# A change to a kernel

A Trainium2 kernel in raw Bass. Each change is traced through the code before it is run; then its result is given, and at the end why.

## The inputs

From the reference program:

~~~python
kernel_name = 'mk_lm_tower_d1_tok_ids256_r4_2d59cb'
~~~

The reference program's inputs, by name, type and shape:

~~~text
x: int32 [8, 1024]
L0_tok_turns: float32 [50257, 4]
L0_tok_poly_coeffs: float32 [4, 5, 64]
L0_attn_Wq: float32 [64, 512]
L0_attn_bq: float32 [512]
L0_attn_Wk: float32 [64, 512]
L0_attn_bk: float32 [512]
L0_attn_Wv: float32 [64, 512]
L0_attn_bv: float32 [512]
L0_attn_Wo: float32 [512, 64]
L0_attn_bo: float32 [64]
L0_ffn_ln1_w: float32 [64]
L0_ffn_ln2_w: float32 [64]
L0_ffn_wq: float32 [64, 64]
L0_ffn_wk: float32 [32, 64]
L0_ffn_wv: float32 [32, 64]
L0_ffn_wo: float32 [64, 64]
L0_ffn_router_w: float32 [8, 64]
L0_ffn_w1: float32 [8, 170, 64]
L0_ffn_w2: float32 [8, 64, 170]
L0_ffn_w3: float32 [8, 170, 64]
~~~

## The kernel

This version passes the check below. Parts that the changes do not touch are left out, as marked.

~~~python
import math
from contextlib import ExitStack
import concourse.bass as bass
from concourse import mybir
ALU = mybir.AluOpType
ACT = mybir.ActivationFunctionType
AX = mybir.AxisListType.X
F32 = mybir.dt.float32
BF16 = mybir.dt.bfloat16
I32 = mybir.dt.int32
P = 128
B, S, D = 8, 1024, 64
NT = B * S // P
TB = S // P
VOCAB, TURNS, DEGS = 50257, 4, 5
H = 8
NHEADS = B * H
PHI = (1.0 + math.sqrt(5.0)) / 2.0
C1 = PHI * math.sqrt(2.0) * 51.85
C2 = math.pi / PHI
ROUND = 1.5 * 2.0 ** 23
QSCALE = 1618.0 / (8.0 * 3.0)
EXPSCALE = 3.0 / (1618.0 * PHI * PHI)
TURN = C1 / (2.0 * math.pi)
EPS = 1e-5
def wait(eng, s, v):
    if not isinstance(v, int) or v > 0:
        eng.wait_ge(s, v)
def held(eng, s, v):
    if not isinstance(v, int) or v > 0:
        eng.wait_ge(s, v)
        eng.nop(nofuse=True)
def embed(nc, ident, hres, xT_dram, wvo, ids, turns, coeffs, Wv, bv, Wo, bo):
    with ExitStack() as ctx:
        def sb(name, shape, dt=F32):
            return ctx.enter_context(nc.sbuf_tensor(name, shape, dt))
        def sem(name):
            return ctx.enter_context(nc.semaphore(name))
# ... lines 39 to 63 left out
        ps_a = ctx.enter_context(nc.psum_tensor("ps_a", [P, 2, 512], F32))
        ps_e = ctx.enter_context(nc.psum_tensor("ps_e", [P, 2, 512], F32))
        ps_x = ctx.enter_context(nc.psum_tensor("ps_x", [P, 2, 1024], F32))
# ... lines 67 to 77 left out
        def _(sp):
            sp.dma_start(ids_i[:], ids.rearrange("b (t p) -> (b t) p", p=P)).then_inc(ids_in, 16)
            sp.dma_start(wv1[0:D, :], Wv).then_inc(w_in, 16)
            sp.dma_start(wv1[D:D + 1, :], bv.rearrange("(a n) -> a n", a=1)).then_inc(w_in, 16)
            sp.dma_start(wo_h[:], Wo.rearrange("(h d) o -> d h o", d=D)).then_inc(w_in, 16)
            sp.dma_start(bo_all[:], bo.partition_broadcast(P)).then_inc(w_in, 16)
            sp.wait_ge(zeroed, 2)
            for j in range(4):
                sp.dma_start(coef4[32 * j:32 * j + TURNS * DEGS, j * D:(j + 1) * D],
                             coeffs.rearrange("t d o -> (t d) o")).then_inc(coef_in, 16)
            for b in range(B):
                sp.wait_ge(nT_sb, b + 1)
                sp.dma_start(xT_dram[:, b * S:(b + 1) * S], xT[:, b % 2, :]).then_inc(nT_out[b % 2], 16)
            for n in nT_out:
                sp.wait_ge(n, 16 * B // 2)
        @block.gpsimd
        def _(pool):
            nc.gpsimd.memset(coef4[:], 0.0).then_inc(zeroed, 1)
            nc.gpsimd.memset(pw[:], 0.0).then_inc(zeroed, 1)
            pool.wait_ge(idx_ok, 1)
            for t in range(NT):
                nc.gpsimd.indirect_dma_start(
                    out=base[:, t, :], out_offset=None, in_=turns[:, :],
                    in_offset=bass.IndirectOffsetOnAxis(ap=idx[:, t:t + 1], axis=0)).then_inc(got, 16)
        @block.scalar
        def _(act):
            act.wait_ge(got, 16 * NT)
            nc.scalar.activation(mag[:], base[:], ACT.Abs).then_inc(magn, 1)
            nc.scalar.activation(sgn[:], base[:], ACT.Sign).then_inc(magn, 1)
            for g in range(NT // 4):
                act.wait_ge(pT, g + 1)
                if g >= 2:
                    act.wait_ge(emb, g - 1)
                nc.scalar.activation(pwT[:, g % 2, :], ps_a[:, g % 2, 0:P], ACT.Copy).then_inc(pT_sb, 1)
            act.wait_ge(wT, 1)
            nc.scalar.activation(wvT[:, 0:4, :], ps_x[0:D, 0, 0:4 * (D + 1)].rearrange("p (h c) -> p h c", h=4),
                                 ACT.Copy).then_inc(wT_sb, 1)
            nc.scalar.activation(wvT[:, 4:8, :], ps_x[0:D, 1, 0:4 * (D + 1)].rearrange("p (h c) -> p h c", h=4),
                                 ACT.Copy).then_inc(wT_sb, 1)
            act.wait_ge(wm, 1)
            nc.scalar.activation(wvo[:], ps_a[0:D + 1, 0, :], ACT.Copy).then_inc(wm_sb, 1)
            act.wait_ge(ln, 3)
            nc.scalar.activation(sq[:], cen[:], ACT.Square).then_inc(sqd, 1)
            act.wait_ge(ln, 5)
            nc.scalar.activation(std[:], var[:], ACT.Sqrt).then_inc(rooted, 1)
            for b in range(B):
                act.wait_ge(nT, b + 1)
                if b >= 2:
                    act.wait_ge(nT_out[b % 2], 16 * (b // 2))
                nc.scalar.activation(xT[:, b % 2, :], ps_x[0:D, b % 2, :], ACT.Copy).then_inc(nT_sb, 1)
        @block.vector
        def _(dve):
            dve.wait_ge(ids_in, 16)
            nc.vector.tensor_copy(ids_f[:], ids_i[:]).then_inc(idf, 1)
            dve.wait_ge(idT, 1)
            nc.vector.tensor_copy(idx[:], ps_a[:, 0, 0:NT]).then_inc(idx_ok, 1)
            dve.wait_ge(magn, 2)
            nc.vector.tensor_scalar(rnd[:], mag[:], ROUND, -ROUND, ALU.add, ALU.add).then_inc(trunc, 1)
            dve.wait_ge(trunc, 1)
            nc.vector.tensor_tensor(over[:], rnd[:], mag[:], ALU.is_gt).then_inc(trunc, 1)
            dve.wait_ge(trunc, 2)
            nc.vector.tensor_tensor(rnd[:], rnd[:], over[:], ALU.subtract).then_inc(trunc, 1)
            dve.wait_ge(trunc, 3)
            dve.wait_ge(zeroed, 2)
            pv = pw[:, :, 0:TURNS * DEGS].rearrange("p n (t d) -> p n t d", d=DEGS)
            nc.vector.memset(pv[:, :, :, 0], 1.0).then_inc(pows, 1)
            nc.vector.tensor_tensor(pv[:, :, :, 1], rnd[:], sgn[:], ALU.mult).then_inc(pows, 1)
            dve.wait_ge(pows, 2)
            for d in range(2, DEGS):
                nc.vector.tensor_tensor(pv[:, :, :, d], pv[:, :, :, d - 1], pv[:, :, :, 1], ALU.mult).then_inc(pows, 1)
                dve.wait_ge(pows, d + 1)
            for e in range(NT // 8):
                dve.wait_ge(emb, 2 * e + 2)
                nc.vector.tensor_copy(hres[:, 8 * e:8 * e + 8, :],
                                      ps_e[:, e % 2, :].rearrange("p (t d) -> p t d", d=D)).then_inc(emb_sb, 1)
            dve.wait_ge(emb_sb, NT // 8)
            nc.vector.tensor_reduce(s1[:], hres[:], AX, ALU.add).then_inc(ln, 1)
            dve.wait_ge(ln, 1)
            nc.vector.tensor_scalar(mean[:], s1[:], 1.0 / D, None, ALU.mult).then_inc(ln, 1)
            dve.wait_ge(ln, 2)
            nc.vector.tensor_tensor(cen[:], hres[:], mean[:].unsqueeze(2).to_broadcast([P, NT, D]),
                                    ALU.subtract).then_inc(ln, 1)
            dve.wait_ge(w_in, 64)
            nc.vector.tensor_tensor(hres[:], hres[:], bo_all[:].unsqueeze(1).to_broadcast([P, NT, D]),
                                    ALU.add)
            dve.wait_ge(sqd, 1)
            nc.vector.tensor_reduce(s2[:], sq[:], AX, ALU.add).then_inc(ln, 1)
            dve.wait_ge(ln, 4)
            nc.vector.tensor_scalar(var[:], s2[:], 1.0 / D, EPS, ALU.mult, ALU.add).then_inc(ln, 1)
            dve.wait_ge(rooted, 1)
            nc.vector.reciprocal(rstd[:], std[:]).then_inc(ln, 1)
            dve.wait_ge(ln, 6)
            for b in range(B):
                if b >= 2:
                    dve.wait_ge(nT, b - 1)
                nc.vector.tensor_tensor(xn[:, b % 2], cen[:, TB * b:TB * b + TB, :],
                                        rstd[:, TB * b:TB * b + TB].unsqueeze(2).to_broadcast([P, TB, D]),
                                        ALU.mult).then_inc(normed, 1)
        @block.tensor
        def _(pe):
            pe.wait_ge(idf, 1)
            nc.tensor.transpose(ps_a[:, 0, 0:NT], ids_f[:], ident[0:NT, 0:NT]).then_inc(idT, 1)
            pe.wait_ge(w_in, 64)
            for h in range(H):
                mm = nc.tensor.transpose(ps_x[0:D, h // 4, (h % 4) * (D + 1):(h % 4 + 1) * (D + 1)],
                                         wv1[:, h * D:(h + 1) * D], ident[0:D + 1, 0:D + 1])
            mm.then_inc(wT, 1)
            pe.wait_ge(coef_in, 64)
            pe.wait_ge(pows, DEGS)
            pe.wait_ge(idx_ok, 1)
            for g in range(NT // 4):
                if g >= 2:
                    pe.wait_ge(pT_sb, g - 1)
                nc.tensor.transpose(ps_a[:, g % 2, 0:P], pw[:, 4 * g:4 * g + 4, :].rearrange("p t c -> p (t c)"),
                                    ident[:]).then_inc(pT, 1)
                pe.wait_ge(pT_sb, g + 1)
                if g >= 4:
                    pe.wait_ge(emb_sb, g // 2 - 1)
                o = (g % 2) * 4 * D
                nc.tensor.matmul(ps_e[:, (g // 2) % 2, o:o + 4 * D], pwT[:, g % 2, :], coef4[:],
                                 start=True, stop=True).then_inc(emb, 1)
            pe.wait_ge(wT_sb, 2)
            for h in range(H):
                mm = nc.tensor.matmul(ps_a[0:D + 1, 0, h * D:(h + 1) * D], wvT[:, h, :], wo_h[:, h, :],
                                      start=True, stop=True)
            mm.then_inc(wm, 1)
            for b in range(B):
                pe.wait_ge(normed, b + 1)
                if b >= 2:
                    pe.wait_ge(nT_sb, b - 1)
                for t in range(TB):
                    mm = nc.tensor.transpose(ps_x[0:D, b % 2, t * P:(t + 1) * P], xn[:, b % 2, t, :], ident[:])
                mm.then_inc(nT, 1)
def lattice(nc, ident, hres, xT_dram, wvo, Wq, bq, Wk, bk):
    RING = 8
    with ExitStack() as ctx:
        def sb(name, shape, dt=F32):
            return ctx.enter_context(nc.sbuf_tensor(name, shape, dt))
        def sem(name):
            return ctx.enter_context(nc.semaphore(name))
# ... lines 218 to 221 left out
        kT = sb("kT", [P, 2, S])
        vo = sb("vo", [P, TB, D])
        mag = sb("mag2", [P, 4, 512])
        wgt = sb("wgt", [P, 4, 512])
        att = sb("att", [P, 2, TB, S])
        nturn = sb("nturn", [P, TB, S], BF16)
        ag = sb("ag", [P, 2 * TB, 512])
        work = sb("work", [P, RING, 512])
        sinb = sb("sinb", [P, RING, 512])
        mx = sb("mx", [P, 2, 2 * TB])
        nb = sb("nb", [P, 2, TB])
        ssum = sb("ssum", [P, TB])
        rs = sb("rs", [P, TB])
        negI = sb("negI", [P, P], BF16)
        halfpi = sb("halfpi", [P, 1])
        banks = ctx.enter_context(nc.psum_tensor("banks", [P, 7, 512], F32))
        outp = ctx.enter_context(nc.psum_tensor("outp", [P, 512], F32))
        names = ("consts loadq loadv projd qk_sb vald v_sb qk mags rounded kept factor filtered bias expd "
                 "recip weights weights2 turned xpose squared gauss agd cosd acd nned sined tmul summed av outd").split()
        (consts, loadq, loadv, projd, qk_sb, vald, v_sb, qk, mags, rounded, kept, factor, filtered, bias,
         expd, recip, weights, weights2, turned, xpose, squared, gauss, agd, cosd, acd, nned, sined, tmul, summed,
         av, outd) = (sem("l_" + n) for n in names)
        NTILE = 2 * TB
        NX = 2 * NTILE
        STEPS = 44
        SCORE = [5, 7, 9, 11] + list(range(12, 24))
        ABS, RND, KEEP, FACT, FILT = (1, 1, 2, 2, 3)
        PROJ, VAL = 18, 25 + STEPS
        EXP = STEPS + 3
        GAUSS = STEPS + 12
        SINE = STEPS + 28
        AV = [SINE + 6 + 8 * k // 5 for k in range(NTILE)]
        OUT = AV[-1] + 1
        EV = 2
        PACE = 2
        TURNS = EXP + 3
        DVE_ROWS = (TB // 2 - 1, TB - 1)
        block = ctx.enter_context(nc.Block())
        def over_heads(eng, iteration):
            iteration(0, 0)
            iteration(1, 1)
            with eng.Fori(1, NHEADS // 2 - 1) as i:
                iteration(2 * i, 0)
                iteration(2 * i + 1, 1)
            for t in range(NHEADS - 2, NHEADS + 2):
                iteration(t, t % 2)
        def stages(t, par, s):
            for stage in (2, 1, 0):
                g = t - stage
                if not isinstance(g, int) or 0 <= g < NHEADS:
                    yield g, (par - stage) % 2, s + STEPS * stage
        def score_bank(n):
            return banks[:, n % 4]
        def gauss_bank(d):
            return banks[:, 4 + d % 3]
        def sine_bank(k):
            return banks[:, 3 + k % 4]
        @block.sync
        def _(sp):
            def tokens(t):
                return xT_dram[:, bass.ds((t // H) * S, S)]
            def load_q(t):
                wait(sp, projd, 2 * t)
                h = t % H
                sp.dma_start(xq[0:D, :], tokens(t)).then_inc(loadq, 16)
                sp.dma_start(wqk[0:D, 0:D], Wq[:, bass.ds(h * D, D)]).then_inc(loadq, 16)
                sp.dma_start(wqk[0:D, D:P], Wk[:, bass.ds(h * D, D)]).then_inc(loadq, 16)
                sp.dma_start(wqk[D:D + 1, 0:D], bq.rearrange("(a n) -> a n", a=1)[:, bass.ds(h * D, D)]).then_inc(loadq, 16)
                sp.dma_start(wqk[D:D + 1, D:P], bk.rearrange("(a n) -> a n", a=1)[:, bass.ds(h * D, D)]).then_inc(loadq, 16)
            def load_v(t):
                wait(sp, vald, t)
                sp.dma_start(xv[0:D, :], tokens(t)).then_inc(loadv, 16)
            load_q(0)
            load_q(1)
            load_v(0)
            with sp.Fori(2, NHEADS) as t:
                load_q(t)
                load_v(t - 1)
            load_v(NHEADS - 1)
        @block.gpsimd
        def _(pool):
            nc.gpsimd.memset(xq[D:D + 1, :], 1.0).then_inc(consts, 1)
            pool.wait_ge(consts, 1)
            nc.gpsimd.memset(xv[D:D + 1, :], 1.0).then_inc(consts, 1)
            pool.wait_ge(consts, 2)
            nc.gpsimd.memset(negI[:], 0.0).then_inc(consts, 1)
            pool.wait_ge(consts, 3)
            nc.gpsimd.affine_select(out=negI[:], in_=negI[:], compare_op=ALU.not_equal, fill=-1.0,
                                    base=0, pattern=[[-1, P]], channel_multiplier=1).then_inc(consts, 1)
            nc.gpsimd.memset(halfpi[:], math.pi / 2).then_inc(consts, 1)
            pool.wait_ge(consts, 5)
            nc.gpsimd.memset(qT[D:P], 0.0).then_inc(consts, 1)
            pool.wait_ge(consts, 6)
            nc.gpsimd.memset(kT[D:P], 0.0).then_inc(consts, 1)
            def iteration(t, par):
                for s in range(STEPS):
                    for g, p, a in stages(t, par, s):
                        k = a - SINE - 5
                        if 0 <= k < NTILE:
                            wait(pool, tmul, NTILE * g + k + 1)
                            nc.gpsimd.tensor_tensor(sinb[:, k % RING], sinb[:, k % RING], work[:, k % RING],
                                                    ALU.add).then_inc(summed, 1)
                        j = a - EXP - 1
                        if 0 <= j < TB and j not in DVE_ROWS:
                            held(pool, recip, TB * g + j + 1)
                            nc.gpsimd.tensor_scalar(att[:, p, j], att[:, p, j], rs[:, j:j + 1], TURN,
                                                    ALU.mult, ALU.mult).then_inc(weights, 1)
            over_heads(pool, iteration)
        @block.scalar
        def _(act):
            act.wait_ge(consts, 7)
            def projections(g, p, c):
                wait(act, projd, 2 * g + c + 1)
                if c == 0:
                    wait(act, qk, NTILE * (g - 1))
                cols = slice(c * 512, (c + 1) * 512)
                nc.scalar.activation(qT[0:D, p, cols], outp[0:D], ACT.Copy, scale=QSCALE).then_inc(qk_sb, 1)
                nc.scalar.activation(kT[0:D, p, cols], outp[D:P], ACT.Copy).then_inc(qk_sb, 1)
            projections(0, 0, 0)
            projections(0, 0, 1)
            def iteration(t, par):
                for s in range(STEPS):
                    for c in range(2):
                        if s == PROJ + EV + 2 * c and (not isinstance(t, int) or t + 1 < NHEADS):
                            projections(t + 1, 1 - par, c)
                    for g, p, a in stages(t, par, s):
                        if a == VAL + EV:
                            wait(act, vald, g + 1)
                            wait(act, av, NTILE * g)
                            nc.scalar.activation(vo[:], outp[:].rearrange("p (t d) -> p t d", d=D),
                                                 ACT.Copy, scale=1.0 / TURN).then_inc(v_sb, 1)
                        j = a - EXP
                        if 0 <= j < TB:
                            wait(act, bias, TB * g + j + 1)
                            nc.scalar.activation(att[:, p, j], att[:, p, j], ACT.Exp,
                                                 bias=nb[:, p, j:j + 1], scale=EXPSCALE,
                                                 accum_out=ssum[:, j:j + 1]).then_inc(expd, 1)
                        k = a - SINE - 1
                        if 0 <= k < NTILE:
                            wait(act, xpose, NX * g + NTILE + k + 1)
                            if k < RING:
                                wait(act, agd, NTILE * (g + 1) - RING + k + 1)
                            else:
                                wait(act, summed, NTILE * g + k - RING + 1)
                            nc.scalar.activation(work[:, k % RING], sine_bank(k), ACT.Sin,
                                                 bias=halfpi[:, 0:1], scale=-C2 / TURN).then_inc(cosd, 1)
                        k = a - SINE - 3
                        if 0 <= k < NTILE:
                            wait(act, nned, NTILE * g + k + 1)
                            wait(act, av, NTILE * g + k - RING + 1)
                            nc.scalar.activation(sinb[:, k % RING], sine_bank(k), ACT.Sin,
                                                 scale=2.0 * math.pi * (1.0 - 2.0 ** -22)).then_inc(sined, 1)
                    for g, p, a in stages(t, par, s):
                        d = a - GAUSS - 1
                        if 0 <= d < NTILE:
                            wait(act, xpose, NX * g + d + 1)
                            if d < RING:
                                wait(act, summed, NTILE * g - RING + d + 1)
                            else:
                                wait(act, agd, NTILE * g + d - RING + 1)
                            nc.scalar.activation(work[:, d % RING], gauss_bank(d), ACT.Square,
                                                 scale=1.0 / TURN).then_inc(squared, 1)
                    for g, p, a in stages(t, par, s):
                        if a - ABS in SCORE:
                            n = SCORE.index(a - ABS)
                            wait(act, qk, NTILE * g + n + 1)
                            wait(act, kept, NTILE * g + n - 3)
                            nc.scalar.activation(mag[:, n % 4], score_bank(n), ACT.Abs).then_inc(mags, 1)
                    for g, p, a in stages(t, par, s):
                        d = a - GAUSS - 1
                        if 0 <= d < NTILE:
                            wait(act, squared, NTILE * g + d + 1)
                            nc.scalar.activation(work[:, d % RING], work[:, d % RING], ACT.Exp,
                                                 scale=-1.0 / PHI).then_inc(gauss, 1)
            over_heads(act, iteration)
        @block.vector
        def _(dve):
            def iteration(t, par):
                for s in range(STEPS):
                    for g, p, a in stages(t, par, s):
                        k = a - SINE - 2
                        if 0 <= k < NTILE:
                            wait(dve, cosd, NTILE * g + k + 1)
                            nc.vector.tensor_tensor(work[:, k % RING], sine_bank(k), work[:, k % RING],
                                                    ALU.mult).then_inc(acd, 1)
# ... lines 407 to 411 left out
                        if a == OUT:
                            wait(dve, av, NTILE * (g + 1))
                            hv = hres[:, bass.ds((g // H) * TB, TB), :]
                            nc.vector.tensor_tensor(hv, outp[:].rearrange("p (t d) -> p t d", d=D), hv,
                                                    ALU.add).then_inc(outd, 1)
                        j = a - EXP - 1
                        if 0 <= j < TB:
                            wait(dve, expd, TB * g + j + 1)
                            nc.vector.reciprocal(rs[:, j:j + 1], ssum[:, j:j + 1]).then_inc(recip, 1)
                        if a - RND in SCORE:
                            n = SCORE.index(a - RND)
                            wait(dve, mags, NTILE * g + n + 1)
                            wait(dve, filtered, NTILE * g + n - 3)
                            nc.vector.tensor_scalar(wgt[:, n % 4], mag[:, n % 4], 1.0 / 6.0, ROUND,
                                                    ALU.add, ALU.add).then_inc(rounded, 1)
                        if a - KEEP in SCORE:
                            n = SCORE.index(a - KEEP)
                            wait(dve, rounded, NTILE * g + n + 1)
                            nc.vector.scalar_tensor_tensor(wgt[:, n % 4], wgt[:, n % 4], ROUND, mag[:, n % 4],
                                                           ALU.subtract, ALU.is_gt).then_inc(kept, 1)
                    for g, p, a in stages(t, par, s):
                        if a - FACT in SCORE:
                            n = SCORE.index(a - FACT)
                            wait(dve, kept, NTILE * g + n + 1)
                            nc.vector.tensor_scalar(wgt[:, n % 4], wgt[:, n % 4], PHI, None,
                                                    ALU.add).then_inc(factor, 1)
                        d = a - GAUSS - 2
                        if 0 <= d < NTILE:
                            wait(dve, gauss, NTILE * g + d + 1)
                            nc.vector.tensor_tensor(ag[:, d], gauss_bank(d), work[:, d % RING],
                                                    ALU.mult).then_inc(agd, 1)
                        j = a - EXP - 1
                        if j in DVE_ROWS:
                            wait(dve, recip, TB * g + j + 1)
                            nc.vector.tensor_scalar(att[:, p, j], att[:, p, j], rs[:, j:j + 1], TURN,
                                                    ALU.mult, ALU.mult).then_inc(weights2, 1)
                        j = a - TURNS
                        if 0 <= j < TB:
                            if j in DVE_ROWS:
                                wait(dve, weights2, 2 * g + j // 4 + 1)
                            else:
                                wait(dve, weights, (TB - 2) * g + j + 1 - j // 4)
                            wait(dve, nned, NTILE * g)
                            nc.vector.tensor_scalar(nturn[:, j], att[:, p, j], ROUND, -ROUND,
                                                    ALU.add, ALU.add).then_inc(turned, 1)
                    for g, p, a in stages(t, par, s):
                        if a - FILT in SCORE:
                            n = SCORE.index(a - FILT)
                            u, c = n // 2, n % 2
                            wait(dve, factor, NTILE * g + n + 1)
                            wait(dve, filtered, NTILE * g + n)
                            wait(dve, xpose, NX * (g - 1))
                            dve.nop(nofuse=True)
                            nc.vector.tensor_tensor_reduce(
                                att[:, p, u, c * 512:(c + 1) * 512], wgt[:, n % 4], score_bank(n), 1.0,
                                mx[:, p, n - 1:n] if c else -3.0e38, ALU.mult, ALU.max,
                                mx[:, p, n:n + 1]).then_inc(filtered, 1)
                        if a - FILT - 1 in SCORE and SCORE.index(a - FILT - 1) % 2 == 1:
                            n = SCORE.index(a - FILT - 1)
                            u = n // 2
                            wait(dve, filtered, NTILE * g + n + 1)
                            nc.vector.tensor_scalar(nb[:, p, u:u + 1], mx[:, p, n:n + 1], -EXPSCALE, None,
                                                    ALU.mult).then_inc(bias, 1)
            over_heads(dve, iteration)
        @block.tensor
        def _(pe):
            pe.wait_ge(consts, 7)
            def project(g, c):
                wait(pe, loadq, 80 * (g + 1))
                if c == 0:
                    wait(pe, outd, g - 2)
                else:
                    wait(pe, qk_sb, 4 * g + 2)
                nc.tensor.matmul(outp[:], wqk[:], xq[:, c * 512:(c + 1) * 512], start=True, stop=True).then_inc(projd, 1)
            project(0, 0)
            project(0, 1)
            def fill(g, p, bank, kt, half):
                wait(pe, weights, (TB - 2) * g + (TB // 2 - 1) * (half + 1))
                wait(pe, weights2, 2 * g + half + 1)
                for i in range(4):
                    mm = nc.tensor.matmul(bank[:, i * P:(i + 1) * P],
                                          att[:, p, 4 * half + i, kt * P:(kt + 1) * P], ident[:],
                                          is_transpose=True, start=(i == 0), stop=(i == 3), skip_group_check=True)
                mm.then_inc(xpose, 1)
            def iteration(t, par):
                for s in range(STEPS):
                    for g, p, a in stages(t, par, s):
                        k = a - SINE - 3
                        if 0 <= k < NTILE:
# ... lines 501 to 507 left out
                            mm.then_inc(nned, 1)
                        if a in SCORE:
                            n = SCORE.index(a)
                            if n < 2:
                                wait(pe, qk_sb, 4 * (g + 1))
# ... lines 513 to 538 left out
                        if a in AV:
                            k = AV.index(a)
                            wait(pe, summed, NTILE * g + k + 1)
                            if k == 0:
# ... lines 543 to 563 left out
NH, NKV, HD = 4, 2, 16
NE, HID = 8, 170
NC = -(-NE * HID // P)
PAIRS = [(e, j) for e in range(NE) for j in range(HID * e // P, (HID * (e + 1) - 1) // P + 1)]
LAG = 2
EPS_RMS = 1e-6
def causal(nc, ident, hres, x2, wqk4, wvT, woT, ln1, cosT, sinT):
    with ExitStack() as ctx:
        def sb(name, shape, dt=F32):
            return ctx.enter_context(nc.sbuf_tensor(name, shape, dt))
        UNITS = [(qt, h) for qt in range(TB) for h in range(NH)]
        NU = len(UNITS)
# ... lines 576 to 585 left out
        one = sb("c_one", [P, P], BF16)
# ... lines 587 to 602 left out
        sc = ctx.enter_context(nc.psum_tensor("c_sc", [P, 2, S], F32))
        pt = ctx.enter_context(nc.psum_tensor("c_pt", [P, 3, 512], F32))
        yp = ctx.enter_context(nc.psum_tensor("c_yp", [P, 512], F32))
        names = ("w_in consts wmul ln sqd rooted scaled xT xT_sb proj cosd sind roped pt_done pt_sb sc_done vd v_sb "
                 "maxed expd yd summed spread recip ynorm wo_add").split()
        (w_in, consts, wmul, ln, sqd, rooted, scaled, xT, xT_sb, proj, cosd, sind, roped, pt_done, pt_sb, sc_done,
         vd, v_sb, maxed, expd, yd, summed, spread, recip, ynorm, wo_add) = (ctx.enter_context(nc.semaphore("c_" + n)) for n in names)
        TURN_AT, APPLY_AT = 2, 3
        NORM_AT = APPLY_AT
        YT_AT, WO_AT = APPLY_AT + 2, APPLY_AT + 4
        PIECES = {9: "x", 13: "p0", 15: "p1", 17: "p2", 19: "p3", 21: "v"}
        SEQUENCE = [x for n in range(NU) for x in [n] + ([PIECES[n]] if n in PIECES else [])]
        SLOT = {kind: i % 2 for i, kind in enumerate(PIECES.values())}
        assert all(SEQUENCE.index(kind) % 2 == s for kind, s in SLOT.items()) and len(SEQUENCE) % 2 == 0
        def score_slot(n):
            return SEQUENCE.index(n) % 2
        def parts(n):
            return UNITS[n][0] // 4 + 1
        def uses(first, last):
            o = []
            for n in range(NU if not last else APPLY_AT + 5):
                m = n - TURN_AT
                if (m >= 0 and not last) or (m < 0 and not first):
                    o += [("g", m, g) for g in range(parts(m % NU))]
                if n == YT_AT and not first:
                    o += [("y", 0), ("y", 1)]
                if n == WO_AT and not first:
                    o += [("w",)]
            return o
        RING = uses(False, False)
        FIRST, LAST = uses(True, False), uses(False, True)
        NR = len(RING)
        SHORT = NR - len(FIRST)
        assert NR % 3 == 0
        def use(b, what):
            if isinstance(b, int):
                return FIRST.index(what) + 1 if b == 0 else NR * b - SHORT + (LAST if b == B else RING).index(what) + 1
            return NR * b - SHORT + RING.index(what) + 1
        def bank(b, what):
            k = use(b, what) if isinstance(b, int) else RING.index(what) + 1 - SHORT
            return pt[:, k % 3]
        def turned(b, n, g=None):
            g = parts(n) - 1 if g is None else g
            over = n + TURN_AT >= NU
            return (b + 1, ("g", n - NU, g)) if over else (b, ("g", n, g))
        def at(b, n, lag):
            return (b, n - lag) if n >= lag else (b - 1, n - lag + NU)
        def steps(b):
            return APPLY_AT + 5 if isinstance(b, int) and b == B else NU
        def pieces(b):
            return not isinstance(b, int) or b + 1 < B
        def exists(b):
            return not isinstance(b, int) or 0 <= b < B
        def over_batches(eng, body):
            body(0, 0)
            with eng.Fori(1, B // 2) as i:
                body(2 * i - 1, 1)
                body(2 * i, 0)
            body(B - 1, (B - 1) % 2)
            body(B, B % 2)
        block = ctx.enter_context(nc.Block())
        @block.sync
        def _(sp):
            for dst, src in ((wqk[:], wqk4), (wv[:], wvT), (wo[:], woT), (cs[:], cosT), (sn[:], sinT),
                             (lnw[:], ln1.rearrange("(p a) -> p a", a=1))):
                sp.dma_start(dst, src).then_inc(w_in, 16)
            sp.wait_ge(w_in, 96)
        @block.gpsimd
        def _(pool):
            for tile, fill, n in ((mask, -1e30, 0), (one, 1.0, 2)):
                nc.gpsimd.memset(tile[:], 0.0).then_inc(consts, 1)
                pool.wait_ge(consts, n + 1)
                nc.gpsimd.affine_select(out=tile[:], in_=tile[:],
                                        compare_op=ALU.is_ge if tile is mask else ALU.not_equal, fill=fill,
                                        base=0, pattern=[[-1, P]], channel_multiplier=1).then_inc(consts, 1)
            nc.gpsimd.memset(own[:], 1.0).then_inc(consts, 1)
            for n, (base, sign) in enumerate(((0, 1), (31, -1))):
                pool.wait_ge(consts, 5 + n)
                nc.gpsimd.affine_select(out=own[:], in_=own[:], compare_op=ALU.is_ge, fill=0.0, base=base,
                                        pattern=[[-32 * sign, NH]], channel_multiplier=sign).then_inc(consts, 1)
            pool.wait_ge(consts, 7)
            def rope(b, par):
                held(pool, sind, 2 * b + 1)
                nc.gpsimd.tensor_tensor(q_r[:], q_r[:], q_s[:], ALU.add).then_inc(summed, 1)
                held(pool, summed, b + 1)
                for h in range(NH):
                    nc.gpsimd.tensor_scalar(q_h[:, par, h], q_r[:], own[:, h:h + 1], 1.0,
                                            ALU.mult, ALU.mult).then_inc(spread, 1)
                held(pool, sind, 2 * b + 2)
                nc.gpsimd.tensor_tensor(k_r[:, par], k_r[:, par], k_s[:], ALU.add).then_inc(roped, 1)
            rope(0, 0)
            def body(b, par):
                if exists(b - 1):
                    held(pool, pt_sb, use(b, ("w",)))
                    xv = x2[:, bass.ds((b - 1) * TB, TB), :]
                    hv = hres[:, bass.ds((b - 1) * TB, TB), :]
                    nc.gpsimd.tensor_tensor(hv, hv, xv, ALU.add).then_inc(wo_add, 1)
                if pieces(b):
                    rope(b + 1, 1 - par)
            over_batches(pool, body)
        @block.scalar
        def _(act):
            act.wait_ge(ln, 3)
            nc.scalar.activation(sq[:], x2[:], ACT.Square).then_inc(sqd, 1)
            act.wait_ge(ln, 5)
            nc.scalar.activation(std[:], var[:], ACT.Sqrt).then_inc(rooted, 1)
            act.wait_ge(ln, 7)
            nc.scalar.activation(sq[:], x2[:], ACT.Square).then_inc(sqd, 1)
            act.wait_ge(ln, 9)
            nc.scalar.activation(rms[:], ms[:], ACT.Sqrt).then_inc(rooted, 1)
            def tokens_out(b):
                wait(act, xT, b + 1)
                wait(act, proj, 4 * b)
                wait(act, vd, b)
                nc.scalar.activation(xsT[:], sc[0:D, SLOT["x"]], ACT.Copy).then_inc(xT_sb, 1)
            def values_out(b, par):
                wait(act, vd, b + 1)
                nc.scalar.activation(v[:, par], sc[:, SLOT["v"], 0:TB * NKV * HD], ACT.Copy).then_inc(v_sb, 1)
            tokens_out(0)
            values_out(0, 0)
            def body(b, par):
                for n in range(steps(b)):
                    if exists(b):
                        wait(act, maxed, NU * b + n + 1)
                        if n >= 4 or exists(b - 1):
                            wait(act, pt_done, use(*turned(*at(b, n, 4))))
                        w = (UNITS[n][0] + 1) * P
                        nc.scalar.activation(pr[:, n % 4, 0:w], sc[:, score_slot(n), 0:w], ACT.Exp,
                                             bias=nm[:, par, n:n + 1], scale=1.0,
                                             accum_out=sm[:, par, n:n + 1]).then_inc(expd, 1)
                    if pieces(b) and PIECES.get(n) == "x":
                        tokens_out(b + 1)
                    if pieces(b) and PIECES.get(n) == "v":
                        values_out(b + 1, 1 - par)
            over_batches(act, body)
        @block.vector
        def _(dve):
            dve.wait_ge(w_in, 96)
            nc.vector.tensor_scalar(wqk[:, 0:2], wqk[:, 0:2], lnw[:, 0:1], 1.0 / math.sqrt(HD),
                                    ALU.mult, ALU.mult).then_inc(wmul, 1)
            nc.vector.tensor_scalar(wqk[:, 2:4], wqk[:, 2:4], lnw[:, 0:1], None, ALU.mult).then_inc(wmul, 1)
            nc.vector.tensor_scalar(wv[:], wv[:], lnw[:, 0:1], None, ALU.mult).then_inc(wmul, 1)
            nc.vector.tensor_reduce(s1[:], hres[:], AX, ALU.add).then_inc(ln, 1)
            dve.wait_ge(ln, 1)
            nc.vector.tensor_scalar(mean[:], s1[:], 1.0 / D, None, ALU.mult).then_inc(ln, 1)
            dve.wait_ge(ln, 2)
            nc.vector.tensor_tensor(x2[:], hres[:], mean[:].unsqueeze(2).to_broadcast([P, NT, D]),
                                    ALU.subtract).then_inc(ln, 1)
            dve.wait_ge(sqd, 1)
            nc.vector.tensor_reduce(s2[:], sq[:], AX, ALU.add).then_inc(ln, 1)
            dve.wait_ge(ln, 4)
            nc.vector.tensor_scalar(var[:], s2[:], 1.0 / D, EPS, ALU.mult, ALU.add).then_inc(ln, 1)
            dve.wait_ge(rooted, 1)
            nc.vector.reciprocal(rstd[:], std[:]).then_inc(ln, 1)
# ... lines 757 to 759 left out
            dve.wait_ge(sqd, 2)
            nc.vector.tensor_reduce(s2[:], sq[:], AX, ALU.add).then_inc(ln, 1)
            dve.wait_ge(ln, 8)
            nc.vector.tensor_scalar(ms[:], s2[:], 1.0 / D, EPS_RMS, ALU.mult, ALU.add).then_inc(ln, 1)
            dve.wait_ge(rooted, 2)
            nc.vector.reciprocal(rinv[:], rms[:]).then_inc(ln, 1)
            dve.wait_ge(ln, 10)
            def scale_tokens(b):
                wait(dve, xT, b)
                nc.vector.tensor_tensor(xs[:], x2[:, bass.ds(b * TB, TB), :],
                                        rinv[:, bass.ds(b * TB, TB)].unsqueeze(2).to_broadcast([P, TB, D]),
                                        ALU.mult).then_inc(scaled, 1)
            def table(b, par, i):
                dst, tab, done = ((q_r[:], cs, cosd), (q_s[:], sn, sind), (k_r[:, par], cs, cosd),
                                  (k_s[:], sn, sind))[i]
                wait(dve, proj, 4 * b + i + 1)
                wait(dve, roped, b)
                nc.vector.tensor_tensor(dst, sc[:, SLOT["p%d" % i]], tab[:], ALU.mult).then_inc(done, 1)
# ... lines 778 to 780 left out
            def body(b, par):
                for n in range(steps(b)):
# ... lines 783 to 813 left out
                    if n == WO_AT and exists(b - 1):
                        wait(dve, pt_done, use(b, ("w",)))
                        xv = x2[:, bass.ds((b - 1) * TB, TB), :]
                        nc.vector.tensor_tensor(xv, bank(b, ("w",)).rearrange("p (t d) -> p t d", d=D), xv,
                                                ALU.add).then_inc(pt_sb, 1)
            over_batches(dve, body)
        @block.tensor
        def _(pe):
            pe.wait_ge(wmul, 3)
            pe.wait_ge(consts, 7)
            def freed(b, item):
                if isinstance(item, int):
                    wait(pe, expd, NU * b + item + 1)
                else:
                    s, count = {"x": (xT_sb, b + 1), "p0": (cosd, 2 * b + 1), "p1": (sind, 2 * b + 1),
                                "p2": (cosd, 2 * b + 2), "p3": (sind, 2 * b + 2), "v": (v_sb, b + 1)}[item]
                    wait(pe, s, count)
# ... lines 831 to 850 left out
            PREPARE = list(PIECES.values())
# ... lines 852 to 924 left out
def experts(nc, ident, hres, x3, router, w1T, w3T, w2T, ln2, out):
    with ExitStack() as ctx:
        def sb(name, shape, dt=F32):
            return ctx.enter_context(nc.sbuf_tensor(name, shape, dt))
# ... lines 929 to 952 left out
        hp = ctx.enter_context(nc.psum_tensor("e_hp", [P, 3, 2, 512], F32))
        op = ctx.enter_context(nc.psum_tensor("e_op", [P, 2, 512], F32))
        names = ("w_in ranked wmul rm sqd rooted scaled xTd xT_sb logit routed lexp hpd silud hhd opd woutd added "
                 "out_dma wsplit xsplit").split()
        (w_in, ranked, wmul, rm, sqd, rooted, scaled, xTd, xT_sb, logit, routed, lexp, hpd, silud, hhd, opd, woutd,
         added, out_dma, wsplit, xsplit) = (ctx.enter_context(nc.semaphore("e_" + n)) for n in names)
        NU = 2 * NC
        NR = 22
        DOWN = [2 * ((HID * (e + 1) - 1) // P) + 1 + LAG for e in range(NE)]
        WEIGH = [n + 1 for n in DOWN]
        PIECES = {4: "x", 8: "l"}
        SEQUENCE = [x for n in range(NU) for x in [n] + ([PIECES[n]] if n in PIECES else [])]
        SLOT = {x: i % 3 for i, x in enumerate(SEQUENCE)}
        assert len(SEQUENCE) % 3 == 0
        def at(b, n, table):
            for e, m in enumerate(table):
                if m % NU == n:
                    yield (b - m // NU, e)
        def exists(b):
            return not isinstance(b, int) or 0 <= b < B
        def steps(b):
            return max(WEIGH) % NU + 1 if isinstance(b, int) and b == B else NU
        def pieces(b):
            return not isinstance(b, int) or b + 1 < B
        def over_batches(eng, body):
            body(0, 0)
            with eng.Fori(1, B // 2) as i:
                body(2 * i - 1, 1)
                body(2 * i, 0)
            body(B - 1, (B - 1) % 2)
            body(B, B % 2)
# ... lines 984 to 986 left out
        def _(sp):
            for dst, src in ((rt[:], router), (w1[0:D], w1T), (w1[D:P], w1T), (w3[0:D], w3T), (w3[D:P], w3T), (w2[:], w2T),
                             (lnw[0:D], ln2.rearrange("(p a) -> p a", a=1)), (lnw[D:P], ln2.rearrange("(p a) -> p a", a=1))):
                sp.dma_start(dst, src).then_inc(w_in, 16)
            sp.wait_ge(w_in, 128)
            def store(b):
                wait(sp, added, NE * (b + 1))
                sp.dma_start(out_v[bass.ds(b, 1)].rearrange("a p t d -> (a p) t d"),
                             hres[:, bass.ds(b * TB, TB), :]).then_inc(out_dma, 16)
            store(0)
            with sp.Fori(1, B) as b:
                store(b)
            sp.wait_ge(out_dma, 16 * B)
        @block.gpsimd
        def _(pool):
            nc.gpsimd.iota(rank_i[:], pattern=[[0, TB], [-1, NE]], base=NE, channel_multiplier=0).then_inc(ranked, 1)
            def add(b):
                for e in range(NE):
                    held(pool, woutd, NE * b + e + 1)
                    held(pool, added, NE * b + e)
                    hv = hres[:, bass.ds(b * TB, TB), :]
                    nc.gpsimd.tensor_tensor(hv, hv, wout[:, e % 2], ALU.add).then_inc(added, 1)
            add(0)
            with pool.Fori(1, B) as b:
                add(b)
        @block.scalar
        def _(act):
            nc.scalar.activation(sq[:], x3[:], ACT.Square).then_inc(sqd, 1)
            act.wait_ge(rm, 2)
            nc.scalar.activation(rms[:], ms[:], ACT.Sqrt).then_inc(rooted, 1)
            def tokens_out(b, par):
                wait(act, xTd, b + 1)
                wait(act, logit, b)
                wait(act, xsplit, 5 * b)
                nc.scalar.activation(xT[:], hp[:, SLOT["x"]].rearrange("p a n -> p (a n)"),
                                     ACT.Copy).then_inc(xT_sb, 1)
            def exponentials(b):
                wait(act, routed, NR * b + 2)
                nc.scalar.activation(prob[:], prob[:], ACT.Exp).then_inc(lexp, 1)
            tokens_out(0, 0)
            exponentials(0)
            def body(b, par):
                for n in range(steps(b)):
                    if exists(b):
                        wait(act, hpd, NU * b + n + 1)
                        wait(act, hhd, NU * b + n - 1)
                        nc.scalar.activation(sl[:, n % 2], hp[:, SLOT[n], 0], ACT.Silu).then_inc(silud, 1)
                    if pieces(b) and PIECES.get(n) == "x":
                        tokens_out(b + 1, 1 - par)
                    if pieces(b) and PIECES.get(n - 2) == "l":
                        exponentials(b + 1)
            over_batches(act, body)
        @block.vector
        def _(dve):
            dve.wait_ge(w_in, 128)
            nc.vector.tensor_scalar(rt[:], rt[:], lnw[0:D, 0:1], None, ALU.mult).then_inc(wmul, 1)
            for t in (w1, w3):
                nc.vector.tensor_scalar(t[:], t[:], lnw[:, 0:1], None, ALU.mult).then_inc(wmul, 1)
            dve.wait_ge(wmul, 3)
            up, low = slice(0, D), slice(D, P)
# ... lines 1047 to 1059 left out
            dve.wait_ge(sqd, 1)
            nc.vector.tensor_reduce(s2[:], sq[:], AX, ALU.add).then_inc(rm, 1)
            dve.wait_ge(rm, 1)
            nc.vector.tensor_scalar(ms[:], s2[:], 1.0 / D, EPS_RMS, ALU.mult, ALU.add).then_inc(rm, 1)
            dve.wait_ge(rooted, 1)
            nc.vector.reciprocal(rinv[:], rms[:]).then_inc(rm, 1)
            dve.wait_ge(rm, 3)
            dve.wait_ge(wmul, 4)
            def scale_tokens(b):
                wait(dve, xTd, b)
                for twice in range(2):
                    nc.vector.tensor_tensor(xs[:, :, twice], x3[:, bass.ds(b * TB, TB), :],
                                            rinv[:, bass.ds(b * TB, TB)].unsqueeze(2).to_broadcast([P, TB, D]),
                                            ALU.mult).then_inc(scaled, 1)
            def split_tokens(b, par):
                def part(n, ins):
                    ins.then_inc(xsplit, 1)
                    wait(dve, xsplit, 5 * b + n)
                wait(dve, xT_sb, b + 1)
                part(1, nc.vector.tensor_copy(xparts[:, 0], xT[:]))
                part(2, nc.vector.tensor_tensor(xrest[:], xT[:], xparts[:, 0], ALU.subtract))
                part(3, nc.vector.tensor_copy(xparts[:, 1], xrest[:]))
                nc.vector.tensor_copy(xp[up, par, 0], xparts[up, 0])
                nc.vector.tensor_copy(xp[low, par, 0], xparts[low, 1])
                nc.vector.tensor_copy(xp[low, par, 1], xparts[low, 0]).then_inc(xsplit, 1)
                part(5, nc.vector.tensor_tensor(xp[up, par, 1], xrest[up], xparts[up, 1], ALU.subtract))
            V = nc.vector
            def wide(x):
                return x[:].unsqueeze(2).to_broadcast([P, TB, NE])
            def did(b, step, ins):
                ins.then_inc(routed, 1)
                wait(dve, routed, NR * b + step)
            def logits_in(b):
                lg = hp[:, SLOT["l"], 0, 0:TB * NE].rearrange("p (t e) -> p t e", e=NE)
                wait(dve, logit, b + 1)
                did(b, 1, V.tensor_reduce(c1[:], lg, AX, ALU.max))
                did(b, 2, V.tensor_tensor(prob[:], lg, wide(c1), ALU.subtract))
            def normalize(b):
                wait(dve, lexp, b + 1)
                did(b, 3, V.tensor_reduce(c2[:], prob[:], AX, ALU.add))
                did(b, 4, V.reciprocal(c3[:], c2[:]))
                did(b, 5, V.tensor_tensor(prob[:], prob[:], wide(c3), ALU.mult))
            def choose(b, first, m, hot, c):
                did(b, first, V.tensor_reduce(m[:], prob[:], AX, ALU.max))
                did(b, first + 1, V.tensor_tensor(tmp[:], prob[:], wide(m), ALU.is_equal))
                did(b, first + 2, V.tensor_tensor(tmp[:], tmp[:], rank[:], ALU.mult))
                did(b, first + 3, V.tensor_reduce(c[:], tmp[:], AX, ALU.max))
                did(b, first + 4, V.tensor_tensor(hot[:], tmp[:], wide(c), ALU.is_equal))
            def choose_first(b):
                choose(b, 6, m1, hot1, c1)
                did(b, 11, V.scalar_tensor_tensor(out=prob[:], in0=hot1[:], scalar=-4.0, in1=prob[:],
                                                  op0=ALU.mult, op1=ALU.add))
            def choose_second(b):
                choose(b, 12, m2, hot2, c2)
            def weights_of(b, par):
                did(b, 17, V.scalar_tensor_tensor(out=c3[:], in0=m1[:], scalar=1e-9, in1=m2[:], op0=ALU.add,
                                                  op1=ALU.add))
                did(b, 18, V.reciprocal(c1[:], c3[:]))
                V.tensor_tensor(m1[:], m1[:], c1[:], ALU.mult)
                did(b, 19, V.tensor_tensor(m2[:], m2[:], c1[:], ALU.mult))
                did(b, 20, V.tensor_tensor(hot1[:], hot1[:], wide(m1), ALU.mult))
                did(b, 21, V.tensor_tensor(hot2[:], hot2[:], wide(m2), ALU.mult))
                did(b, 22, V.tensor_tensor(wts[:, par], hot1[:], hot2[:], ALU.add))
# ... lines 1123 to 1164 left out
            def freed(b, item):
                if item == "x":
                    wait(pe, xT_sb, b + 1)
                elif item == "l":
                    wait(pe, routed, NR * b + 2)
                else:
                    wait(pe, hhd, NU * b + item + 1)
# ... lines 1172 to 1226 left out
def tower(nc, a, out):
    with ExitStack() as ctx:
        ident = ctx.enter_context(nc.sbuf_tensor("ident", [P, P], F32))
        hres = ctx.enter_context(nc.sbuf_tensor("hres", [P, NT, D], F32))
        wvo = ctx.enter_context(nc.sbuf_tensor("wvo", [D + 1, H * D], F32))
        xT_dram = nc.dram_tensor("xT_dram", (D, B * S), F32, kind="Internal").ap()
        made = ctx.enter_context(nc.semaphore("made"))
        with nc.Block() as block:
            @block.gpsimd
            def _(pool):
                nc.gpsimd.memset(ident[:], 0.0).then_inc(made, 1)
                pool.wait_ge(made, 1)
                nc.gpsimd.affine_select(out=ident[:], in_=ident[:], compare_op=ALU.not_equal, fill=1.0,
                                        base=0, pattern=[[-1, P]], channel_multiplier=1).then_inc(made, 1)
                pool.wait_ge(made, 2)
        embed(nc, ident, hres, xT_dram, wvo, a["x"], a["L0_tok_turns"], a["L0_tok_poly_coeffs"],
              a["L0_attn_Wv"], a["L0_attn_bv"], a["L0_attn_Wo"], a["L0_attn_bo"])
        lattice(nc, ident, hres, xT_dram, wvo, a["L0_attn_Wq"], a["L0_attn_bq"], a["L0_attn_Wk"],
                a["L0_attn_bk"])
        x2 = ctx.enter_context(nc.sbuf_tensor("x2", [P, NT, D], F32))
        causal(nc, ident, hres, x2, a["wqk4"], a["wvT"], a["woT"], a["L0_ffn_ln1_w"], a["cosT"], a["sinT"])
        experts(nc, ident, hres, x2, a["routerT"], a["w1T"], a["w3T"], a["w2T"], a["L0_ffn_ln2_w"], out)
_INS = ["x", "L0_tok_turns", "L0_tok_poly_coeffs", "L0_attn_Wq", "L0_attn_bq", "L0_attn_Wk", "L0_attn_bk",
# ... lines 1250 to 1252 left out
    def spread(w, heads, swap):
        o = _np.zeros((D, P), w.dtype)
        for h in range(NH):
            r = w[heads[h] * HD:(heads[h] + 1) * HD]
            if swap:
                r = _np.concatenate([r[HD // 2:], r[:HD // 2]])
            o[:, 32 * h:32 * h + HD] = r.T
        return o
# ... lines 1261 to 1268 left out
    def hid(n):
        w = _np.asarray(inputs["L0_ffn_" + n])
        o = _np.zeros((D, NC * P), w.dtype)
        o[:, :NE * HID] = w.transpose(2, 0, 1).reshape(D, NE * HID)
        return o
# ... lines 1274 to 1286 left out
def kernel(**inputs):
# ... lines 1288 to 1294 left out
    for name, a in given.items():
        a = _np.ascontiguousarray(a)
        arrays[f"in_{name}"] = a
        aps[name] = nc.dram_tensor(f"in_{name}", a.shape, _mybir.dt.from_np(a.dtype), kind="ExternalInput").ap()
    out = nc.dram_tensor("out", (B, S, D), _mybir.dt.float32, kind="ExternalOutput").ap()
# ... lines 1300 to 1303 left out
~~~

## The check

Each version is built for the chip and then run in the instruction-level simulator with its race detector on. The run must end, and the outputs must be finite and agree with the reference within bounds. A version can fail by a data race, a semaphore race, a deadlock, NaN or inf, wrong values, a read of memory that it has not written, or a refusal by the build. The simulator fills memory that was never written with NaN and refuses most reads of bytes that still belong to an earlier tile. The race detector takes semaphore waits and drains, with what follows from them, as order. Queue order serves between TensorE's matmuls and transposes, except in the row-tile case below; on another engine it does not order a compute instruction's write after an earlier compute instruction's read, whatever the distance. It also counts as data races, when nothing orders them, two engines on one PSUM bank and 32-partition quadrant, reads included; two matmuls from different row tiles of one tiling mode into one bank and quadrant; and two Pool instructions in which different Q7 cores both read or both write the same 16 partitions, the cores being counted from each operand's start partition. A wait on an engine's compute instruction covers its earlier compute instructions. Most reads of SBUF or PSUM bytes last written under another tensor's name are refused, padding included.

## Change 1, to the kernel above

~~~diff
--- before.py
+++ after.py
@@ -234,6 +234,7 @@
         rs = sb("rs", [P, TB])
         negI = sb("negI", [P, P], BF16)
         halfpi = sb("halfpi", [P, 1])
+        phi1 = sb("phi1", [P, 1])
         banks = ctx.enter_context(nc.psum_tensor("banks", [P, 7, 512], F32))
         outp = ctx.enter_context(nc.psum_tensor("outp", [P, 512], F32))
         names = ("consts loadq loadv projd qk_sb vald v_sb qk mags rounded kept factor filtered bias expd "
@@ -310,8 +311,10 @@
                                     base=0, pattern=[[-1, P]], channel_multiplier=1).then_inc(consts, 1)
             nc.gpsimd.memset(halfpi[:], math.pi / 2).then_inc(consts, 1)
             pool.wait_ge(consts, 5)
+            nc.gpsimd.memset(phi1[:], PHI).then_inc(consts, 1)
+            pool.wait_ge(consts, 6)
             nc.gpsimd.memset(qT[D:P], 0.0).then_inc(consts, 1)
-            pool.wait_ge(consts, 6)
+            pool.wait_ge(consts, 7)
             nc.gpsimd.memset(kT[D:P], 0.0).then_inc(consts, 1)
             def iteration(t, par):
                 for s in range(STEPS):
@@ -329,7 +332,7 @@
             over_heads(pool, iteration)
         @block.scalar
         def _(act):
-            act.wait_ge(consts, 7)
+            act.wait_ge(consts, 8)
             def projections(g, p, c):
                 wait(act, projd, 2 * g + c + 1)
                 if c == 0:
@@ -388,6 +391,12 @@
                             wait(act, kept, NTILE * g + n - 3)
                             nc.scalar.activation(mag[:, n % 4], score_bank(n), ACT.Abs).then_inc(mags, 1)
                     for g, p, a in stages(t, par, s):
+                        if a - FACT in SCORE:
+                            n = SCORE.index(a - FACT)
+                            wait(act, kept, NTILE * g + n + 1)
+                            nc.scalar.activation(wgt[:, n % 4], wgt[:, n % 4], ACT.Identity,
+                                                 bias=phi1[:, 0:1], scale=1.0).then_inc(factor, 1)
+                    for g, p, a in stages(t, par, s):
                         d = a - GAUSS - 1
                         if 0 <= d < NTILE:
                             wait(act, squared, NTILE * g + d + 1)
@@ -430,11 +439,6 @@
                             nc.vector.scalar_tensor_tensor(wgt[:, n % 4], wgt[:, n % 4], ROUND, mag[:, n % 4],
                                                            ALU.subtract, ALU.is_gt).then_inc(kept, 1)
                     for g, p, a in stages(t, par, s):
-                        if a - FACT in SCORE:
-                            n = SCORE.index(a - FACT)
-                            wait(dve, kept, NTILE * g + n + 1)
-                            nc.vector.tensor_scalar(wgt[:, n % 4], wgt[:, n % 4], PHI, None,
-                                                    ALU.add).then_inc(factor, 1)
                         d = a - GAUSS - 2
                         if 0 <= d < NTILE:
                             wait(dve, gauss, NTILE * g + d + 1)
@@ -475,7 +479,7 @@
             over_heads(dve, iteration)
         @block.tensor
         def _(pe):
-            pe.wait_ge(consts, 7)
+            pe.wait_ge(consts, 8)
             def project(g, c):
                 wait(pe, loadq, 80 * (g + 1))
                 if c == 0:
~~~

### Trace

1. The diff, hunk by hunk.
- Hunk 1 adds SBUF tensor `phi1`, [P, 1] fp32.
- Hunk 2 (GpSimd) adds `memset(phi1[:], PHI)` with one more `consts` increment and one more wait; the wait before the `kT` memset goes from 6 to 7.
- Hunk 3 raises ScalarE's opening wait on `consts` from 7 to 8.
- Hunk 4 adds, on ScalarE, an in-place `Identity` on `wgt[:, n % 4]` with bias `phi1[:, 0:1]`; it waits on `kept` and increments `factor`.
- Hunk 5 removes VectorE's add of `PHI`, its wait on `kept` and its `factor` increment.
- Hunk 6 raises TensorE's opening wait on `consts` from 7 to 8.

2. Hunks 1, 2, 3, 6: `consts`. Increments in order: `xq` 1, `xv` 2, `negI` memset 3, `affine_select` 4, `halfpi` 5, `phi1` 6, `qT` 7, `kT` 8. The Pool waits on 5, 6 and 7 each stand between the increment they name and the next one, so each value has one meaning. Both consumers wait for the total, 8. `phi1` is written under its own name on all 128 partitions before ScalarE's first instruction. `phi1` itself holds 4 bytes per partition.

3. Operands of hunk 4. Input, output and bias are fp32 SBUF on 128 partitions. The Trainium skill, "ScalarE: Activation LUTs", states that the bias may be a per-partition pointer applied in one fused multiply-add with a single rounding, and that identity is in every table set with a 1 ULP budget. `wgt` holds 0 or 1, so the result is `PHI` or `PHI + 1` as before, to within that budget.

4. Accesses to `wgt[:, n % 4]`, with global index N = 16g + n. RND (VectorE) writes, KEEP (VectorE) rewrites, FACT (now ScalarE) rewrites, FILT (VectorE) reads. FACT waits `kept >= N + 1`; FILT waits `factor >= N + 1`; RND of N + 4 waits `filtered >= N + 1` through `NTILE * g + n - 3`. For N = 0: `kept` 1, `factor` 1, and RND of 4 needs `filtered` 1. For N = 1023: `kept` 1024, `factor` 1024. `factor` has one incrementing engine again, in order of N. The chain on `wgt` is closed by those three waits and KEEP's wait on `rounded`.

5. Deadlock? SCORE steps are 5, 7, 9, 11, 12, ..., 23, all at stage 0. At step a = SCORE[n] + 2 ScalarE issues Abs, then FACT of n, which needs KEEP of n from VectorE's first loop in the same step. For n = 5 (a = 15) that loop holds RND of n = 6, needing Abs 6, which ScalarE issues just before FACT in step 15, and `filtered >= 3`, issued at step 12. Its other printed waits: `cosd` and `expd` come from ScalarE's previous step, and `rounded` from VectorE's own previous step; `av` at `OUT` = 103 (s = 15) needs `AV[-1]` = 102, one step earlier. FILT of n runs at step SCORE[n] + 3, after FACT. The printed waits form no cycle. Lines 407 to 411 and TensorE's lines 501 to 563 are partly left out.

6. The wait removed with hunk 5: `wait(dve, kept, NTILE * g + n + 1)`. It stood on VectorE directly after the first loop of step SCORE[n] + 2, and KEEP of n is the last instruction of that loop, stage 0 coming last. It therefore marked every first-loop VectorE instruction of that step complete, those of stages 2 and 1 included. What depended on that? The first loop holds, at k = a - SINE - 2, `tensor_tensor(work[:, k % RING], sine_bank(k), work[:, k % RING])`, incrementing `acd`, with further lines left out after it.

7. FILT reads `score_bank(n)` = `banks[:, n % 4]`, waiting on `factor`. FACT waited on `kept >= N + 1` on ScalarE, so FILT of n still follows KEEP of n through `factor`, one step later. VectorE's knowledge of step a's first loop now arrives at the end of step a + 1 at the latest, rather than in the middle of step a. The question is which instruction in that window writes what the first loop read, or reads what it wrote.

8. The window on VectorE, FACT steps s = 7, 9, 11, 13, 14, ..., 25. Second loop of step s:
- GAUSS: d = a - 58; stage 1 gives s = 14..29, d = 0..15. It writes `ag[:, d]`, reads `work[:, d % 8]`, waits on `gauss`.
- `weights2`: j = a - 48, j = 3 at s = 7, j = 7 at s = 11; it waits on `recip` for the reciprocal of the same step's first loop.
- `nturn`: j = a - 50, s = 6..13; it waits `nned >= 16g` and the weight semaphores.
First loop: the sine product has k = a - 74, so s = 30..43 at stage 1 and s = 0, 1 at stage 2. None falls in steps 7..25. The `tmul` producer feeds Pool at k = a - 77 (last at a = 92, s = 4), so it is issued before step 5 unless the unseen waits say otherwise. `OUT` at s = 15 reads `outp` and `hres`; the next access to `hres` is a whole iteration later.

9. First loop of step s + 1. RND of n + 1 or n + 2 writes another `wgt` slot, guarded by `filtered`; KEEP waits on `rounded`. The reciprocal writes `rs[:, j]`, j = s - 4 for s = 4..11; its last readers belong to the previous head, 44 steps back, and FILT's waits on `filtered` in between cover VectorE's own, while Pool's reads reach VectorE through the `weights` waits of `nturn`. `ag[:, d]`, written from s = 14, was last used for the earlier head before many FILT waits. The suspicion of step 6 ends with each window access holding its own wait.

10. PSUM banks across engines. FACT touches no PSUM. Does the move let ScalarE's Abs and VectorE's FILT share a bank? Abs of n reads bank n % 4 after `qk >= N + 1`; FILT of n follows it through `mags`, `rounded`, `kept`, `factor`. Abs of n + 4 needs TensorE's refill of that bank, whose waits beyond `qk_sb` are left out and unchanged by the diff. `filtered` keeps its producer and counts.

11. Neighbours on ScalarE. Before FACT stands Abs into `mag[:, (n + 1) % 4]`, a different tensor; after it stands the Exp on `work`, with its wait on `squared`. Abs keeps `kept >= N - 3` for the `mag` slot. `wait(act, kept, ...)` values only rise, and `kept` has a single producer. FILT still has its `nop(nofuse=True)` after three waits.

12. Weighing. `consts` totals 8 on all sides, `phi1` is written before its read, the value is unchanged, and the lost `kept` wait guarded no access found in steps 8 and 9. The riskiest new access is ScalarE's in-place write of `wgt[:, n % 4]`; `wait(act, kept, NTILE * g + n + 1)` closes it before, and `wait(dve, factor, NTILE * g + n + 1)` after. The version should pass.

Verdict before the run: it passes the check (chance of passing: 85 in 100).

### Result

The version passed the check. It also gave the right result on a Trainium2 chip.

## Why change 1 passed

A near version failed with a data race:

~~~text
RaceCondition: Serialization hazard (Pool instruction with Q7 core 4 writing SBUF partitions 64-79 then Pool instruction with Q7 core 0 writing SBUF partitions 64-79): the earlier instruction is Pool instruction #79 and engine Pool is only synchronized with Pool instructions through #78 when the current instruction issues; two Q7 cores both reading, or both writing, the same 16 SBUF partitions at the same time can corrupt data and hang the Pool engine (seen on trn2 hardware). Make the Pool engine wait for the earlier instruction's completion before it issues the current one.
Earlier instruction:
[cut]
~~~

From that version to this one:

~~~diff
--- before.py
+++ after.py
@@ -312,7 +312,8 @@
             nc.gpsimd.memset(halfpi[:], math.pi / 2).then_inc(consts, 1)
             pool.wait_ge(consts, 5)
-            nc.gpsimd.memset(phi1[:], PHI)
+            nc.gpsimd.memset(phi1[:], PHI).then_inc(consts, 1)
+            pool.wait_ge(consts, 6)
             nc.gpsimd.memset(qT[D:P], 0.0).then_inc(consts, 1)
-            pool.wait_ge(consts, 6)
+            pool.wait_ge(consts, 7)
             nc.gpsimd.memset(kT[D:P], 0.0).then_inc(consts, 1)
             def iteration(t, par):
@@ -332,5 +333,5 @@
         @block.scalar
         def _(act):
-            act.wait_ge(consts, 7)
+            act.wait_ge(consts, 8)
             def projections(g, p, c):
                 wait(act, projd, 2 * g + c + 1)
@@ -479,5 +480,5 @@
         @block.tensor
         def _(pe):
-            pe.wait_ge(consts, 7)
+            pe.wait_ge(consts, 8)
             def project(g, c):
                 wait(pe, loadq, 80 * (g + 1))
~~~

The weakest place was the new Pool memset, not the move to ScalarE. `nc.gpsimd.memset(phi1[:], PHI)` writes all 128 partitions, and the next Pool instruction, `nc.gpsimd.memset(qT[D:P], 0.0)`, starts at partition 64. The deciding rule comes from the check and its message. Q7 cores are counted from each operand's start partition, and two different cores must not write the same 16 partitions unordered, even in different tensors. Partitions 64-79 go to core 4 for `phi1` and to core 0 for `qT[D:P]`.

The near version had no increment on the `phi1` memset and no wait after it. Its message names cores 4 and 0 on partitions 64-79, with synchronization only through #78. The pair is cut off, but #79 is likely the `phi1` memset. This version adds `.then_inc(consts, 1)` and `pool.wait_ge(consts, 6)` between the two. In the original kernel `pool.wait_ge(consts, 5)` protected the `qT` memset from the `halfpi` memset in the same way.

The Trainium skill, "GPSIMD Engine Reference", agrees that consecutive Pool instructions are no barrier between cores. The near version on a chip: not run.

On `wgt`, the waits on `kept` and `factor` enclose the moved add.

The trace in hindsight. Step 2 decided it, partly by another reason. It checked the `consts` waits only as counts and never tested the Q7 core overlap of `phi1[:]` and `qT[D:P]`. Step 12 therefore named `wgt` as riskiest, while the near version failed on Pool.

Step 5, "ScalarE issues Abs, then FACT of n", and step 11, "Before FACT stands Abs", hold only for n = 3..14. For n = 0, 1, 2, 15, SCORE[n] + 1 is 6, 8, 10, 24, none in SCORE. Step 11's "after it stands the Exp on `work`" fails at s = 7, 9, 11, since that Exp runs at s = 13..28. Its "values only rise" is also false, without harm: FACT of n = 3 waits for `kept` 16g + 4 at s = 13, and Abs of n = 5 then waits for 16g + 2 at s = 14. Step 6's "directly after the first loop" is false once stage 1 exists: the removed wait belonged to stage 0, so stage 1's second-loop instructions (`weights2`, `nturn` or the `ag` product) were issued before it in every FACT step.

Steps 5, 8, 9 and 10 rested partly on left-out lines; the pass settles those doubts.

To carry over. When a Pool instruction is inserted next to another whose operand starts at a different partition, work out which Q7 core handles each shared 16-partition group, counting from each start partition. Then, where different cores both read or both write a group, check that a wait that covers the earlier instruction, directly or through other engines, or an explicit drain stands between the two, even if the tensors differ.
